# A change to a kernel

A Trainium2 kernel in Tile for eight cores. Each change is traced through the code before it is run; then its result is given, and at the end why.

## The inputs

From the reference program:

~~~python
kernel_name = 'mk_adj_preln_d4_adj_r2_de08dc'
~~~

The reference program's inputs, by name, type and shape, before any split over the cores:

~~~text
x: bfloat16 [8, 1024, 256]
adj: bfloat16 [1024, 1024]
L0_gnn_weight: bfloat16 [256, 256]
L0_gnn_bias: bfloat16 [256]
L1_gnn_weight: bfloat16 [256, 256]
L1_gnn_bias: bfloat16 [256]
L2_gnn_w_qkv: bfloat16 [256, 768]
L2_gnn_w_proj: bfloat16 [256, 256]
L2_gnn_b_proj: bfloat16 [256]
L2_gnn_ln_gamma: bfloat16 [256]
L2_gnn_ln_beta: bfloat16 [256]
L3_gnn_Wq: bfloat16 [256, 256]
L3_gnn_bq: bfloat16 [256]
L3_gnn_Wk: bfloat16 [256, 256]
L3_gnn_bk: bfloat16 [256]
L3_gnn_Wv: bfloat16 [256, 256]
L3_gnn_bv: bfloat16 [256]
L3_gnn_Wo: bfloat16 [256, 256]
L3_gnn_bo: bfloat16 [256]
~~~

## The kernel

This version passes the check below.

~~~python
from concourse import mybir
import concourse.bass as bass
from concourse.masks import make_identity
F32 = mybir.dt.float32
BF = mybir.dt.bfloat16
AF = mybir.ActivationFunctionType
ALU = mybir.AluOpType
AX = mybir.AxisListType
NT = 8
H2 = 512
SCALE = 32.0 ** -0.5
LAG = 3
def input_shard_spec():
    return {"x": (("core_a", "core_b", "hbm"), None, None)}
def kernel(tc, ins, outs):
    nc = tc.nc
    with (
        tc.sbuf_pool(name="c", bufs=1) as c,
        tc.sbuf_pool(name="w", bufs=2) as w,
        tc.sbuf_pool(name="pp", bufs=3) as pp,
        tc.psum_pool(name="ps", bufs=3) as ps,
        tc.psum_pool(name="po", bufs=1) as po,
    ):
        nc.scalar.preload_act_table_set("natural_log_exp_and_others")
        def const(shape, dt, name, tag=None, bufs=1):
            return c.tile(shape, dt, name=name, tag=tag or name, bufs=bufs)
        x_bf = const([128, NT, 256], BF, "x_bf")
        nc.sync.dma_start(out=x_bf[:], in_=ins["x"][0].rearrange("(p t) d -> p t d", t=NT))
        adj = const([128, NT, 1024], BF, "adj", "A")
        adj_src = ins["adj"][:, :].rearrange("(p t) m -> p t m", t=NT)
        for t in range(NT):
            (nc.scalar if t % 2 == 0 else nc.sync).dma_start(out=adj[:, t, :], in_=adj_src[:, t, :])
        ident = const([128, 128], BF, "ident")
        make_identity(nc, ident[:])
        ones = const([128, 128], BF, "ones")
        nc.gpsimd.memset(ones[:], 1.0)
        zeros = const([128, 512], BF, "zeros")
        nc.vector.memset(zeros[:], 0.0)
        eps = const([128, 1], F32, "eps")
        nc.gpsimd.memset(eps[:], 1e-5)
        def load_w(name, ncols):
            t_ = const([128, 2, ncols], BF, "W" + name)
            nc.sync.dma_start(out=t_[:], in_=ins[name][:, :].rearrange("(k p) o -> p k o", p=128))
            return t_
        def load_bc(name):
            t_ = const([128, 256], BF, "B" + name)
            nc.sync.dma_start(out=t_[:], in_=ins[name][:].unsqueeze(0).broadcast_to([128, 256]))
            return t_
        def load_row(name):
            t_ = const([1, 256], BF, "R" + name)
            nc.sync.dma_start(out=t_[:], in_=ins[name][:].unsqueeze(0))
            return t_
        def load_col(name):
            t_ = const([128, 2], BF, "C" + name)
            nc.sync.dma_start(out=t_[:], in_=ins[name][:].rearrange("(k p) -> p k", p=128))
            f_ = const([128, 2], F32, "F" + name)
            nc.gpsimd.tensor_copy(f_[:], t_[:])
            return f_
        W0 = load_w("L0_gnn_weight", 256)
        b0 = load_row("L0_gnn_bias")
        W1 = load_w("L1_gnn_weight", 256)
        b1 = load_bc("L1_gnn_bias")
        Wqkv = load_w("L2_gnn_w_qkv", 768)
        Wp = load_w("L2_gnn_w_proj", 256)
        bp = load_row("L2_gnn_b_proj")
        gam = load_bc("L2_gnn_ln_gamma")
        bet = load_bc("L2_gnn_ln_beta")
        Wq = load_w("L3_gnn_Wq", 256)
        Wk = load_w("L3_gnn_Wk", 256)
        Wv = load_w("L3_gnn_Wv", 256)
        Wo = load_w("L3_gnn_Wo", 256)
        bq = load_col("L3_gnn_bq")
        bk = load_col("L3_gnn_bk")
        bv = load_row("L3_gnn_bv")
        bo = load_row("L3_gnn_bo")
        def psum(dt=F32):
            return ps.tile([128, 2, 512 if dt == F32 else 1024], dt, name="S", tag="S")
        def ln_coeffs(srcs, tag, rowscale=None):
            n = len(srcs)
            st = w.tile([128, n, 6], F32, name="st" + tag)
            mv = w.tile([128, n, 2], F32, name="mv" + tag)
            for i in range(n):
                nc.vector.bn_stats(st[:, i, :], srcs[i])
            for i in range(n):
                nc.vector.bn_aggr(mv[:, i, :], st[:, i, :])
            rs = w.tile([128, n], F32, name="rs" + tag)
            nc.scalar.activation(rs[:], mv[:, :, 1], AF.Ln, bias=eps[:])
            nc.scalar.activation(rs[:], rs[:], AF.Exp, scale=-0.5)
            if rowscale is not None:
                nc.vector.tensor_tensor(rs[:], rs[:], rowscale, op=ALU.mult)
            nb = w.tile([128, n], F32, name="nb" + tag)
            nc.vector.scalar_tensor_tensor(nb[:], mv[:, :, 0], -1.0, rs[:], op0=ALU.mult, op1=ALU.mult)
            return rs, nb
        def ln_relu(src, dst, hf, rowscale=None, steady=False):
            ts = range(hf * 4, hf * 4 + 4)
            rs, nb = ln_coeffs([src[:, t, :] for t in ts], "h", None if rowscale is None else rowscale[:, hf * 4 : hf * 4 + 4])
            for i, t in enumerate(ts):
                sc, bi = rs[:, i : i + 1], nb[:, i : i + 1]
                if steady:
                    eng = nc.gpsimd if i % 2 else nc.vector
                    eng.tensor_scalar(dst[:, t, :], src[:, t, :], sc, bi, op0=ALU.mult, op1=ALU.add)
                elif i % 2 == 0:
                    nc.scalar.activation(dst[:, t, :], src[:, t, :], AF.Relu, scale=sc, bias=bi)
                else:
                    nc.vector.tensor_scalar(dst[:, t, :], src[:, t, :], sc, bi, op0=ALU.mult, op1=ALU.add)
                    nc.vector.tensor_scalar(dst[:, t, :], dst[:, t, :], 0.0, None, op0=ALU.max)
        evac_i = [0]
        def evac(dst, src, both=True):
            evac_i[0] += 1
            if both and evac_i[0] % 2:
                nc.scalar.activation(dst, src, AF.Copy)
            else:
                nc.vector.tensor_copy(dst, src)
        h0 = const([128, NT, 256], BF, "h0", "hh", 2)
        adjT = const([128, NT, 1024], BF, "adjT")
        deg = const([128, NT], F32, "deg")
        maskT = const([128, NT, 1024], BF, "maskT", "M")
        amx = const([128, NT], F32, "amx")
        ET = const([128, NT, 1024], BF, "ET")
        x1 = const([128, NT, 256], F32, "x1", "xx", 2)
        x1b = x1
        h1 = const([128, NT, 256], BF, "h1", "hh", 2)
        x2 = const([128, NT, 256], F32, "x2", "xx", 2)
        x2b = x2
        rdeg = const([128, NT], F32, "rdeg")
        dpos = const([128, NT], F32, "dpos")
        def transpose_adj(t0):
            tp = psum(BF)
            for a in range(2):
                blk = adj[:, t0 + a, :].rearrange("p (q s) -> p s q", s=NT)
                for s in range(NT):
                    nc.tensor.transpose(tp[:, a, s * 128 : (s + 1) * 128], blk[:, s, :], ident[:])
            return tp
        def adj_evac(t0, tp):
            for a in range(2):
                t = t0 + a
                dst, src = adjT[:, :, t * 128 : (t + 1) * 128], tp[:, a, :].rearrange("p (s q) -> p s q", s=NT)
                if a == 0:
                    nc.scalar.activation(dst, src, AF.Copy)
                else:
                    nc.vector.tensor_copy(dst, src)
        def degree(t):
            junk = w.tile([128, 1024], BF, name="junk", tag="df")
            nc.scalar.activation(junk[:], adj[:, t, :], AF.Copy, accum_out=deg[:, t : t + 1])
        def row_max():
            n = 512
            src = adj
            while n >= 64:
                nc.vector.tensor_tensor(ET[:, :, 0:n], src[:, :, 0:n], src[:, :, n : 2 * n], op=ALU.max)
                src = ET
                n //= 2
            nc.vector.reduce_max(amx[:].unsqueeze(2), ET[:, :, 0:64], axis=AX.X)
        def mask_rows(t):
            nc.vector.tensor_scalar(maskT[:, t, :], adjT[:, t, :], 0.0, None, op0=ALU.not_equal)
        def e_diff(t):
            nc.vector.tensor_scalar(adj[:, t, :], adj[:, t, :], amx[:, t : t + 1], None, op0=ALU.subtract)
        def e_rows(t):
            tp = po.tile([128, 1024], BF, name="O" if t % 2 else "Z")
            blk = adj[:, t, :].rearrange("p (q s) -> p s q", s=NT)
            for s in range(NT):
                nc.tensor.transpose(tp[:, s * 128 : (s + 1) * 128], blk[:, s, :], ident[:])
            nc.scalar.activation(ET[:, :, t * 128 : (t + 1) * 128], tp[:].rearrange("p (s q) -> p s q", s=NT), AF.Exp, scale=1e9)
        def y_mm(yp, h, nh, ms, ds=(0, 1)):
            for d in ds:
                for m in ms:
                    nc.tensor.matmul(
                        yp[:, d, :], lhsT=h[:, m, d * 128 : (d + 1) * 128], rhs=adjT[:, m, nh * H2 : (nh + 1) * H2],
                        start=(m == 0), stop=(m == NT - 1),
                    )
        def y_evac(yp, act=False):
            yT = w.tile([128, 2, 512], BF, name="yT")
            if act:
                nc.scalar.activation(yT[:, 0, :], yp[:, 0, :], AF.Copy)
            else:
                nc.vector.tensor_copy(yT[:, 0, :], yp[:, 0, :])
            nc.scalar.activation(yT[:, 1, :], yp[:, 1, :], AF.Copy)
            return yT
        def gconv_z(yT, W, nh, brow):
            zp = psum()
            for i in range(4):
                o_ = zp[:, i // 2, (i % 2) * 256 : (i % 2 + 1) * 256]
                for d in range(2):
                    nc.tensor.matmul(o_, lhsT=yT[:, d, i * 128 : (i + 1) * 128], rhs=W[:, d, :], start=(d == 0), stop=(d == 1 and brow is None))
                if brow is not None:
                    nc.tensor.matmul(o_, lhsT=ones[0:1, :], rhs=brow[0:1, :], start=False, stop=True)
            return zp
        def fin0(nh, zp):
            for a in range(2):
                t = nh * 4 + a * 2
                nc.vector.tensor_tensor(
                    x1[:, t : t + 2, :].rearrange("p t d -> p (t d)"), zp[:, a, :], x_bf[:, t : t + 2, :].rearrange("p t d -> p (t d)"), op=ALU.add
                )
        def fin1(nh, zp):
            for i in range(4):
                t = nh * 4 + i
                nc.vector.scalar_tensor_tensor(
                    x2[:, t, :], zp[:, i // 2, (i % 2) * 256 : (i % 2 + 1) * 256], rdeg[:, t : t + 1], x1b[:, t, :], op0=ALU.mult, op1=ALU.add
                )
        def ln1(hf):
            ln_relu(x1, h1, hf, rowscale=rdeg)
            for t in range(hf * 4, hf * 4 + 4):
                nc.gpsimd.tensor_tensor(x1b[:, t, :], x1[:, t, :], b1[:], op=ALU.add)
        def qkv(hbuf, T, nh, wq, wk, wv, cols, bvrow, relu, both):
            hT, QT, KT, V = T
            ns = slice(nh * H2, (nh + 1) * H2)
            def do_t():
                tp = psum(BF)
                for d in range(2):
                    for i in range(4):
                        nc.tensor.transpose(tp[:, d, i * 128 : (i + 1) * 128], hbuf[:, nh * 4 + i, d * 128 : (d + 1) * 128], ident[:])
                for d in range(2):
                    if relu:
                        nc.vector.tensor_scalar(hT[:, d, ns], tp[:, d, 0:512], 0.0, None, op0=ALU.max)
                    else:
                        evac(hT[:, d, ns], tp[:, d, 0:512], both)
            def do_qk(dst, wt, bi):
                qp = psum()
                for g in range(2):
                    for d in range(2):
                        nc.tensor.matmul(qp[:, g, :], lhsT=wt(d)[:, g * 128 : (g + 1) * 128], rhs=hT[:, d, ns], start=(d == 0), stop=(d == 1))
                    if cols is None:
                        evac(dst[:, g, ns], qp[:, g, :], both)
                    else:
                        nc.vector.tensor_scalar(dst[:, g, ns], qp[:, g, :], cols[bi][:, g : g + 1], None, op0=ALU.add)
            def do_v():
                vp = psum()
                for i in range(4):
                    t = nh * 4 + i
                    o_ = vp[:, i // 2, (i % 2) * 256 : (i % 2 + 1) * 256]
                    for d in range(2):
                        nc.tensor.matmul(o_, lhsT=hT[:, d, t * 128 : (t + 1) * 128], rhs=wv(d), start=(d == 0), stop=(d == 1 and bvrow is None))
                    if bvrow is not None:
                        nc.tensor.matmul(o_, lhsT=ones[0:1, :], rhs=bvrow[0:1, :], start=False, stop=True)
                for a in range(2):
                    evac(V[:, nh * 4 + a * 2 : nh * 4 + a * 2 + 2, :].rearrange("p t d -> p (t d)"), vp[:, a, :], both)
            return [do_t, lambda: do_qk(KT, wk, 1), lambda: do_qk(QT, wq, 0), do_v]
        def qkv_tiles(tag):
            return (
                const([128, 2, 1024], BF, "hT" + tag, "hT", 1), const([128, 2, 1024], BF, "QT" + tag, "QT", 2),
                const([128, 2, 1024], BF, "KT" + tag, "KT", 2), const([128, NT, 256], BF, "V" + tag, "V", 2),
            )
        h2 = const([128, NT, 256], BF, "h2", "hh", 2)
        T2 = qkv_tiles("2")
        side = []
        unit_i = [0]
        def qkv2(hf):
            return qkv(h2, T2, hf, lambda d: Wqkv[:, d, 0:256], lambda d: Wqkv[:, d, 256:512], lambda d: Wqkv[:, d, 512:768], None, None, False, True)
        ET_ = mybir.EngineType
        with tc.manual_schedule(engines={ET_.PE, ET_.DVE, ET_.Activation}):
            warm = psum()
            for i in range(8):
                nc.tensor.matmul(warm[:, i % 2, :], lhsT=ones[:], rhs=zeros[:], start=True, stop=True)
            tps = [transpose_adj(0)]
            ln_relu(x_bf, h0, 0)
            adj_evac(0, tps[0])
            tps.append(transpose_adj(2))
            ln_relu(x_bf, h0, 1)
            adj_evac(2, tps[1])
            for t in (4, 6):
                adj_evac(t, transpose_adj(t))
            for t in range(5):
                degree(t)
            yp0, yp1 = psum(), psum()
            y_mm(yp0, h0, 0, range(8))
            row_max()
            yT0 = y_evac(yp0)
            y_mm(yp1, h0, 1, range(8), (0,))
            for t in range(5, 8):
                degree(t)
            zp0 = gconv_z(yT0, W0, 0, b0)
            nc.vector.tensor_scalar(dpos[:], deg[:], 0.0, None, op0=ALU.is_gt)
            nc.vector.tensor_scalar(rdeg[:], deg[:], 1e-18, None, op0=ALU.max)
            nc.scalar.activation(rdeg[:], rdeg[:], AF.Ln)
            nc.scalar.activation(rdeg[:], rdeg[:], AF.Exp, scale=-0.5)
            nc.vector.tensor_tensor(rdeg[:], rdeg[:], dpos[:], op=ALU.mult)
            for t in range(0, 4):
                e_diff(t)
            fin0(0, zp0)
            y_mm(yp1, h0, 1, range(8), (1,))
            yT1 = y_evac(yp1, True)
            ln1(0)
            zp1 = gconv_z(yT1, W0, 1, b0)
            e_rows(0)
            yps = [psum(), psum()]
            for nh in range(2):
                y_mm(yps[nh], h1, nh, range(4))
            fin0(1, zp1)
            ln1(1)
            y_mm(yps[0], h1, 0, range(4, 8))
            y_mm(yps[1], h1, 1, range(4, 8))
            for t in range(4, NT):
                e_diff(t)
            e_rows(1)
            for t in range(NT):
                mask_rows(t)
            yT0 = y_evac(yps[0])
            zp0 = gconv_z(yT0, W1, 0, None)
            yT1 = y_evac(yps[1], True)
            fin1(0, zp0)
            zp1 = gconv_z(yT1, W1, 1, None)
            ln_relu(x2, h2, 0)
            fin1(1, zp1)
            for t in range(2, NT):
                e_rows(t)
            fs = qkv2(0)
            fs[0]()
            fs[1]()
            fs[2]()
            ln_relu(x2, h2, 1)
            fs[3]()
        for i, f in enumerate(qkv2(1)):
            side.append((1 + 2 * i, f))
        for t in range(NT):
            nc.gpsimd.tensor_tensor(x2b[:, t, :], x2[:, t, :], bet[:], op=ALU.add)
        x3 = const([128, NT, 256], F32, "x3", "xx", 2)
        h3 = const([128, NT, 256], BF, "h3", "hh", 2)
        T3 = qkv_tiles("3")
        def proj(OT, Wt, brow, nt):
            op_ = psum()
            res = []
            for i in range(nt):
                o_ = op_[:, i // 2, (i % 2) * 256 : (i % 2 + 1) * 256]
                for g in range(2):
                    nc.tensor.matmul(o_, lhsT=OT[:, g, i * 128 : (i + 1) * 128], rhs=Wt[:, g, :], start=(g == 0), stop=False)
                nc.tensor.matmul(o_, lhsT=ones[0:1, :], rhs=brow[0:1, :], start=False, stop=True)
                res.append(o_)
            return res
        def tail2(t0, nt, OT):
            u0 = unit_i[0]
            side.append((u0 + 3, lambda: tail2_a(t0, nt, OT)))
            fs = qkv(h3, T3, t0 // 4, lambda d: Wq[:, d, :], lambda d: Wk[:, d, :], lambda d: Wv[:, d, :], (bq, bk), bv, True, False)
            for i, f in enumerate(fs):
                side.append((u0 + 10 + i, f))
        def tail2_a(t0, nt, OT):
            hf = t0 // 4
            ops = proj(OT, Wp, bp, nt)
            rs, nb = ln_coeffs(ops, "t")
            s1 = w.tile([128, 4, 256], F32, name="s1", bufs=1)
            u = w.tile([128, 4, 256], BF, name="u", bufs=1)
            for i in range(nt):
                nc.vector.tensor_scalar(u[:, i, :], ops[i], rs[:, i : i + 1], nb[:, i : i + 1], op0=ALU.mult, op1=ALU.add)
                nc.vector.tensor_tensor(s1[:, i, :], ops[i], x2b[:, t0 + i, :], op=ALU.add)
                eng = nc.gpsimd if i % 2 else nc.vector
                eng.tensor_tensor(u[:, i, :], u[:, i, :], gam[:], op=ALU.mult)
                eng.tensor_tensor(x3[:, t0 + i, :], s1[:, i, :], u[:, i, :], op=ALU.add)
            ln_relu(x3, h3, hf, steady=True)
        everyB = []
        def tail3(t0, nt, OT):
            side.append((unit_i[0] + 3, lambda: tail3_a(t0, nt, OT)))
        def tail3_a(t0, nt, OT):
            ops = proj(OT, Wo, bo, nt)
            mine = w.tile([128, nt, 256], BF, name="mine%d" % nt)
            for i in range(nt):
                nc.vector.tensor_tensor(mine[:, i, :], ops[i], x3[:, t0 + i, :], op=ALU.add)
            if t0 == 0:
                every = const([128, 8, nt * 256], BF, "everyA", "A")
            else:
                if t0 == 4:
                    everyB.append(const([128, 2, 8, 512], BF, "everyB", "M"))
                every = everyB[0][:, t0 // 2 - 2]
            with tc.collective(replica_groups=[list(range(8))], shared_outs=[every[:]], sems=1) as cc:
                (recv,) = cc.sems
                cc.remote_dma_broadcast_einops(
                    every[:], mine[:].rearrange("p a b -> p (a b)"), remote_sem=recv, repeat="R p f -> S p R f"
                )
                cc.wait_inc(recv, 16, acquire=[every[:]])
            dst = outs[0][:, :, :].rearrange("r (p t) d -> p r t d", t=NT)
            for r in range(8):
                (nc.sync if r % 2 else nc.scalar).dma_start(
                    out=dst[:, r, t0 : t0 + nt, :].rearrange("p t d -> p (t d)"), in_=every[:, r, :],
                )
        class Pass:
            def __init__(self, T, mask, tail, t0, nt, g, shared):
                self.__dict__.update(locals())
                self.cnt = 0
                self.O = None
        backlog = []
        def emit_exp(ps_, kts, hp):
            hT, QT, KT, V = ps_.T
            q0, nq = ps_.t0 * 128, ps_.nt * 128
            g = ps_.g
            S = psum()
            for jj in range(2):
                j = hp * 2 + jj
                sl = slice(32 * j, 32 * j + 32)
                for ki, kt in enumerate(kts):
                    nc.tensor.matmul(
                        S[:, jj, ki * nq : (ki + 1) * nq], lhsT=KT[sl, g, kt * 128 : (kt + 1) * 128], rhs=QT[sl, g, q0 : q0 + nq],
                        start=True, stop=True,
                    )
            P = pp.tile([128, 2, 512], BF, name="P")
            nc.scalar.activation(P[:], S[:], AF.Exp, scale=SCALE)
            PM = pp.tile([128, 2, 512], BF, name="PM", bufs=14)
            if len(kts) == 1:
                mk = ps_.mask[:, kts[0], q0 : q0 + nq].unsqueeze(1).broadcast_to([128, 2, nq])
                nc.vector.tensor_tensor(PM[:], P[:], mk, op=ALU.mult)
            else:
                mk = ps_.mask[:, kts[0] : kts[-1] + 1, q0 : q0 + nq]
                for jj in range(2):
                    nc.vector.tensor_tensor(
                        PM[:, jj, :].rearrange("p (k q) -> p k q", k=len(kts)), P[:, jj, :].rearrange("p (k q) -> p k q", k=len(kts)),
                        mk, op=ALU.mult,
                    )
            return PM
        def emit_pv(ps_, kts, PMs):
            hT, QT, KT, V = ps_.T
            nq = ps_.nt * 128
            if ps_.O is None:
                ps_.O = po.tile([128, 512], F32, name="O")
                ps_.Z = po.tile([128, 512], F32, name="Z")
            for ki, kt in enumerate(kts):
                for dst, is_o in ((ps_.O, True), (ps_.Z, False)):
                    for j in range(4):
                        hh = ps_.g * 4 + j
                        sl = slice(32 * j, 32 * j + 32)
                        nc.tensor.matmul(
                            dst[sl, 0:nq], lhsT=V[:, kt, hh * 32 : hh * 32 + 32] if is_o else ones[:, 0:32],
                            rhs=PMs[j // 2][:, j % 2, ki * nq : (ki + 1) * nq],
                            start=(ps_.cnt == 0), stop=(ps_.cnt == NT - 1),
                        )
                ps_.cnt += 1
            if ps_.cnt == NT:
                nb_ = nq // 32
                zt = w.tile([128, 512], F32, name="zt", bufs=1)
                rzs = w.tile([128, 16], F32, name="rzs")
                rz = w.tile([128, 512], F32, name="rz")
                nc.vector.transpose(zt[:, 0:nq], ps_.Z[:, 0:nq])
                nc.vector.reciprocal(rzs[:, 0:nb_], zt[:, 0:nq].rearrange("p (b r) -> p b r", r=32)[:, :, 0])
                nc.vector.transpose(rz[:, 0:nq], rzs[:, 0:nb_].unsqueeze(2).broadcast_to([128, nb_, 32]))
                OT = ps_.shared
                nc.vector.tensor_tensor(OT[:, ps_.g, 0:nq], ps_.O[:, 0:nq], rz[:, 0:nq], op=ALU.mult)
                if ps_.g == 1:
                    ps_.tail(ps_.t0, ps_.nt, OT)
        def mk_pair(T, mask, tail, t0, nt):
            OT = w.tile([128, 2, 512], BF, name="OT")
            return [Pass(T, mask, tail, t0, nt, g, OT) for g in range(2)]
        units = []
        def add(ps_, kt_groups):
            for kts in kt_groups:
                units.append((ps_, kts))
        full = [[k] for k in range(8)]
        pairs = [[k, k + 1] for k in range(0, 8, 2)]
        a0, a1 = mk_pair(T2, maskT, tail2, 0, 4)
        add(a0, full[:4]); add(a1, full[:4]); add(a0, full[4:]); add(a1, full[4:])
        a0, a1 = mk_pair(T2, maskT, tail2, 4, 4)
        add(a0, full); add(a1, full)
        a0, a1 = mk_pair(T3, ET, tail3, 0, 4)
        add(a0, full[:4]); add(a1, full[:4]); add(a0, full[4:]); add(a1, full[4:])
        for t0 in (4, 6):
            a0, a1 = mk_pair(T3, ET, tail3, t0, 2)
            add(a0, pairs); add(a1, pairs)
        active = [None]
        step_i = [0]
        hold = [0]
        def drain(limit, most):
            for _ in range(most):
                sel = None
                for i, (ps_, kts, PMs, st) in enumerate(backlog):
                    if active[0] is ps_ or (active[0] is None and step_i[0] >= hold[0]):
                        sel = i
                        break
                if sel is None or backlog[sel][3] > step_i[0] - limit:
                    return False
                ps_, kts, PMs, st = backlog.pop(sel)
                active[0] = ps_
                emit_pv(ps_, kts, PMs)
                if ps_.cnt == NT:
                    active[0] = None
                    hold[0] = step_i[0] + 2
            return True
        def run_side(upto):
            while side and min(s_[0] for s_ in side) <= upto:
                i = min(range(len(side)), key=lambda k: side[k][0])
                side.pop(i)[1]()
        with tc.manual_schedule(engines={mybir.EngineType.PE}):
            for ps_, kts in units:
                PMs = []
                for hp in range(2):
                    run_side(unit_i[0])
                    PMs.append(emit_exp(ps_, kts, hp))
                    unit_i[0] += 1
                backlog.append((ps_, kts, PMs, step_i[0]))
                drain(2, 2)
                step_i[0] += 1
            while backlog:
                hold[0] = 0
                step_i[0] += 8
                drain(0, 1)
            run_side(1 << 30)
~~~

## The check

Each version is built for the chip and then run in the instruction-level simulator with its race detector on. The run must end, and the outputs must be finite and agree with the reference within bounds. A version can fail by a data race, a semaphore race, a deadlock, NaN or inf, wrong values, a read of memory that it has not written, or a refusal by the build. The simulator fills memory that was never written with NaN and refuses most reads of bytes that still belong to an earlier tile. Tile gives a tile its slot at its first write; tiles of one tag take their slots in the order in which the code first writes them, while other ready work may be reordered; a deadlock over slots is found when the kernel is built. The race detector takes semaphore waits and drains, with what follows from them, as order. Queue order serves between TensorE's matmuls and transposes, except in the row-tile case below; on another engine it does not order a compute instruction's write after an earlier compute instruction's read, whatever the distance. It also counts as data races, when nothing orders them, two engines on one PSUM bank and 32-partition quadrant, reads included; two matmuls from different row tiles of one tiling mode into one bank and quadrant; and two Pool instructions in which different Q7 cores both read or both write the same 16 partitions, the cores being counted from each operand's start partition. A wait on an engine's compute instruction covers its earlier compute instructions. Most reads of SBUF or PSUM bytes last written under another tensor's name are refused, padding included.

## Change 1, to the kernel above

~~~diff
--- before.py
+++ after.py
@@ -38,6 +38,8 @@
         nc.vector.memset(zeros[:], 0.0)
         eps = const([128, 1], F32, "eps")
         nc.gpsimd.memset(eps[:], 1e-5)
+        mhalf = const([128, 4], F32, "mhalf")
+        nc.gpsimd.memset(mhalf[:], -0.5)
         def load_w(name, ncols):
             t_ = const([128, 2, ncols], BF, "W" + name)
             nc.sync.dma_start(out=t_[:], in_=ins[name][:, :].rearrange("(k p) o -> p k o", p=128))
@@ -200,39 +202,40 @@
             ln_relu(x1, h1, hf, rowscale=rdeg)
             for t in range(hf * 4, hf * 4 + 4):
                 nc.gpsimd.tensor_tensor(x1b[:, t, :], x1[:, t, :], b1[:], op=ALU.add)
-        def qkv(hbuf, T, nh, wq, wk, wv, cols, bvrow, relu, both):
+        def qkv(hbuf, T, t0, nt, wq, wk, wv, cols, bvrow, relu, both):
             hT, QT, KT, V = T
-            ns = slice(nh * H2, (nh + 1) * H2)
+            n = nt * 128
+            ns = slice(t0 * 128, t0 * 128 + n)
             def do_t():
                 tp = psum(BF)
                 for d in range(2):
-                    for i in range(4):
-                        nc.tensor.transpose(tp[:, d, i * 128 : (i + 1) * 128], hbuf[:, nh * 4 + i, d * 128 : (d + 1) * 128], ident[:])
+                    for i in range(nt):
+                        nc.tensor.transpose(tp[:, d, i * 128 : (i + 1) * 128], hbuf[:, t0 + i, d * 128 : (d + 1) * 128], ident[:])
                 for d in range(2):
                     if relu:
-                        nc.vector.tensor_scalar(hT[:, d, ns], tp[:, d, 0:512], 0.0, None, op0=ALU.max)
+                        nc.vector.tensor_scalar(hT[:, d, ns], tp[:, d, 0:n], 0.0, None, op0=ALU.max)
                     else:
-                        evac(hT[:, d, ns], tp[:, d, 0:512], both)
+                        evac(hT[:, d, ns], tp[:, d, 0:n], both)
             def do_qk(dst, wt, bi):
                 qp = psum()
                 for g in range(2):
                     for d in range(2):
-                        nc.tensor.matmul(qp[:, g, :], lhsT=wt(d)[:, g * 128 : (g + 1) * 128], rhs=hT[:, d, ns], start=(d == 0), stop=(d == 1))
+                        nc.tensor.matmul(qp[:, g, 0:n], lhsT=wt(d)[:, g * 128 : (g + 1) * 128], rhs=hT[:, d, ns], start=(d == 0), stop=(d == 1))
                     if cols is None:
-                        evac(dst[:, g, ns], qp[:, g, :], both)
+                        evac(dst[:, g, ns], qp[:, g, 0:n], both)
                     else:
-                        nc.vector.tensor_scalar(dst[:, g, ns], qp[:, g, :], cols[bi][:, g : g + 1], None, op0=ALU.add)
+                        nc.vector.tensor_scalar(dst[:, g, ns], qp[:, g, 0:n], cols[bi][:, g : g + 1], None, op0=ALU.add)
             def do_v():
                 vp = psum()
-                for i in range(4):
-                    t = nh * 4 + i
+                for i in range(nt):
+                    t = t0 + i
                     o_ = vp[:, i // 2, (i % 2) * 256 : (i % 2 + 1) * 256]
                     for d in range(2):
                         nc.tensor.matmul(o_, lhsT=hT[:, d, t * 128 : (t + 1) * 128], rhs=wv(d), start=(d == 0), stop=(d == 1 and bvrow is None))
                     if bvrow is not None:
                         nc.tensor.matmul(o_, lhsT=ones[0:1, :], rhs=bvrow[0:1, :], start=False, stop=True)
-                for a in range(2):
-                    evac(V[:, nh * 4 + a * 2 : nh * 4 + a * 2 + 2, :].rearrange("p t d -> p (t d)"), vp[:, a, :], both)
+                for a in range(nt // 2):
+                    evac(V[:, t0 + a * 2 : t0 + a * 2 + 2, :].rearrange("p t d -> p (t d)"), vp[:, a, :], both)
             return [do_t, lambda: do_qk(KT, wk, 1), lambda: do_qk(QT, wq, 0), do_v]
         def qkv_tiles(tag):
             return (
@@ -244,7 +247,7 @@
         side = []
         unit_i = [0]
         def qkv2(hf):
-            return qkv(h2, T2, hf, lambda d: Wqkv[:, d, 0:256], lambda d: Wqkv[:, d, 256:512], lambda d: Wqkv[:, d, 512:768], None, None, False, True)
+            return qkv(h2, T2, hf * 4, 4, lambda d: Wqkv[:, d, 0:256], lambda d: Wqkv[:, d, 256:512], lambda d: Wqkv[:, d, 512:768], None, None, False, hf == 0)
         ET_ = mybir.EngineType
         with tc.manual_schedule(engines={ET_.PE, ET_.DVE, ET_.Activation}):
             warm = psum()
@@ -309,7 +312,7 @@
             ln_relu(x2, h2, 1)
             fs[3]()
         for i, f in enumerate(qkv2(1)):
-            side.append((1 + 2 * i, f))
+            side.append((4 + 3 * i, f))
         for t in range(NT):
             nc.gpsimd.tensor_tensor(x2b[:, t, :], x2[:, t, :], bet[:], op=ALU.add)
         x3 = const([128, NT, 256], F32, "x3", "xx", 2)
@@ -317,41 +320,72 @@
         T3 = qkv_tiles("3")
         def proj(OT, Wt, brow, nt):
             op_ = psum()
-            res = []
             for i in range(nt):
                 o_ = op_[:, i // 2, (i % 2) * 256 : (i % 2 + 1) * 256]
                 for g in range(2):
                     nc.tensor.matmul(o_, lhsT=OT[:, g, i * 128 : (i + 1) * 128], rhs=Wt[:, g, :], start=(g == 0), stop=False)
                 nc.tensor.matmul(o_, lhsT=ones[0:1, :], rhs=brow[0:1, :], start=False, stop=True)
-                res.append(o_)
-            return res
+            return [op_]
+        ready = set()
+        def later(*steps):
+            u = unit_i[0]
+            for du, f in steps:
+                u += du
+                side.append((u, f))
+        def ln_stats(srcs, tag):
+            n = len(srcs)
+            st = w.tile([128, n, 6], F32, name="st" + tag)
+            mv = w.tile([128, n, 2], F32, name="mv" + tag)
+            for i in range(n):
+                nc.vector.bn_stats(st[:, i, :], srcs[i])
+            for i in range(n):
+                nc.vector.bn_aggr(mv[:, i, :], st[:, i, :])
+            rs = w.tile([128, n], F32, name="rs" + tag)
+            nc.gpsimd.tensor_scalar(rs[:], mv[:, :, 1], 1e-5, None, op0=ALU.add)
+            nc.gpsimd.tensor_tensor(rs[:], rs[:], mhalf[:, 0:n], op=ALU.pow)
+            return mv, rs
+        def ln_bias(mv, rs, tag):
+            nb = w.tile([128, mv.shape[1]], F32, name="nb" + tag)
+            nc.vector.scalar_tensor_tensor(nb[:], mv[:, :, 0], -1.0, rs[:], op0=ALU.mult, op1=ALU.mult)
+            return nb
         def tail2(t0, nt, OT):
-            u0 = unit_i[0]
-            side.append((u0 + 3, lambda: tail2_a(t0, nt, OT)))
-            fs = qkv(h3, T3, t0 // 4, lambda d: Wq[:, d, :], lambda d: Wk[:, d, :], lambda d: Wv[:, d, :], (bq, bk), bv, True, False)
-            for i, f in enumerate(fs):
-                side.append((u0 + 10 + i, f))
-        def tail2_a(t0, nt, OT):
-            hf = t0 // 4
-            ops = proj(OT, Wp, bp, nt)
-            rs, nb = ln_coeffs(ops, "t")
-            s1 = w.tile([128, 4, 256], F32, name="s1", bufs=1)
-            u = w.tile([128, 4, 256], BF, name="u", bufs=1)
-            for i in range(nt):
-                nc.vector.tensor_scalar(u[:, i, :], ops[i], rs[:, i : i + 1], nb[:, i : i + 1], op0=ALU.mult, op1=ALU.add)
-                nc.vector.tensor_tensor(s1[:, i, :], ops[i], x2b[:, t0 + i, :], op=ALU.add)
-                eng = nc.gpsimd if i % 2 else nc.vector
-                eng.tensor_tensor(u[:, i, :], u[:, i, :], gam[:], op=ALU.mult)
-                eng.tensor_tensor(x3[:, t0 + i, :], s1[:, i, :], u[:, i, :], op=ALU.add)
-            ln_relu(x3, h3, hf, steady=True)
+            k = {}
+            tag = "t%d" % nt
+            def p0():
+                ops = proj(OT, Wp, bp, nt)
+                o = w.tile([128, 4, 256], BF, name="to", bufs=1)[:, 0:nt, :]
+                for a in range(nt // 2):
+                    nc.vector.tensor_copy(o[:, 2 * a : 2 * a + 2, :].rearrange("p t d -> p (t d)"), ops[0][:, a, :])
+                k["mv"], k["rs"] = ln_stats([o[:, i, :] for i in range(nt)], tag)
+                s1 = w.tile([128, 4, 256], F32, name="ts", bufs=1)[:, 0:nt, :]
+                for i in range(nt):
+                    nc.gpsimd.tensor_tensor(s1[:, i, :], o[:, i, :], x2b[:, t0 + i, :], op=ALU.add)
+                k["o"], k["s1"] = o, s1
+            def p1():
+                o, s1, rs = k["o"], k["s1"], k["rs"]
+                nb = ln_bias(k["mv"], rs, tag)
+                for i in range(nt):
+                    nc.vector.tensor_scalar(o[:, i, :], o[:, i, :], rs[:, i : i + 1], nb[:, i : i + 1], op0=ALU.mult, op1=ALU.add)
+                nc.vector.tensor_tensor(o, o, gam[:].unsqueeze(1).broadcast_to([128, nt, 256]), op=ALU.mult)
+                nc.vector.tensor_tensor(x3[:, t0 : t0 + nt, :], s1, o, op=ALU.add)
+                k["mv"], k["rs"] = ln_stats([x3[:, t0 + i, :] for i in range(nt)], tag)
+            def p2():
+                rs = k["rs"]
+                nb = ln_bias(k["mv"], rs, tag)
+                for i in range(nt):
+                    eng = nc.gpsimd if i % 2 else nc.vector
+                    eng.tensor_scalar(h3[:, t0 + i, :], x3[:, t0 + i, :], rs[:, i : i + 1], nb[:, i : i + 1], op0=ALU.mult, op1=ALU.add)
+            fs = qkv(h3, T3, t0, nt, lambda d: Wq[:, d, :], lambda d: Wk[:, d, :], lambda d: Wv[:, d, :], (bq, bk), bv, True, False)
+            later((2, p0), (nt // 2 + 2, p1), (nt // 2 + 2, p2), (2, fs[0]), (1, fs[1]), (1, fs[2]), (1, lambda: (fs[3](), ready.update(range(t0, t0 + nt)))))
         everyB = []
         def tail3(t0, nt, OT):
-            side.append((unit_i[0] + 3, lambda: tail3_a(t0, nt, OT)))
+            later((3, lambda: tail3_a(t0, nt, OT)))
         def tail3_a(t0, nt, OT):
             ops = proj(OT, Wo, bo, nt)
             mine = w.tile([128, nt, 256], BF, name="mine%d" % nt)
-            for i in range(nt):
-                nc.vector.tensor_tensor(mine[:, i, :], ops[i], x3[:, t0 + i, :], op=ALU.add)
+            for a in range(nt // 2):
+                nc.vector.tensor_tensor(mine[:, 2 * a : 2 * a + 2, :].rearrange("p t d -> p (t d)"), ops[0][:, a, :],
+                    x3[:, t0 + 2 * a : t0 + 2 * a + 2, :].rearrange("p t d -> p (t d)"), op=ALU.add)
             if t0 == 0:
                 every = const([128, 8, nt * 256], BF, "everyA", "A")
             else:
@@ -390,17 +424,13 @@
                     )
             P = pp.tile([128, 2, 512], BF, name="P")
             nc.scalar.activation(P[:], S[:], AF.Exp, scale=SCALE)
-            PM = pp.tile([128, 2, 512], BF, name="PM", bufs=14)
-            if len(kts) == 1:
-                mk = ps_.mask[:, kts[0], q0 : q0 + nq].unsqueeze(1).broadcast_to([128, 2, nq])
-                nc.vector.tensor_tensor(PM[:], P[:], mk, op=ALU.mult)
-            else:
-                mk = ps_.mask[:, kts[0] : kts[-1] + 1, q0 : q0 + nq]
-                for jj in range(2):
-                    nc.vector.tensor_tensor(
-                        PM[:, jj, :].rearrange("p (k q) -> p k q", k=len(kts)), P[:, jj, :].rearrange("p (k q) -> p k q", k=len(kts)),
-                        mk, op=ALU.mult,
-                    )
+            PM = pp.tile([128, 2, 512], BF, name="PM", bufs=18)
+            eng = nc.gpsimd if unit_i[0] % 4 == 2 else nc.vector
+            nk = len(kts)
+            mk = ps_.mask[:, kts[0] : kts[-1] + 1, q0 : q0 + nq].unsqueeze(1).broadcast_to([128, 2, nk, nq])
+            eng.tensor_tensor(
+                PM[:].rearrange("p a (k q) -> p a k q", k=nk), P[:].rearrange("p a (k q) -> p a k q", k=nk), mk, op=ALU.mult
+            )
             return PM
         def emit_pv(ps_, kts, PMs):
             hT, QT, KT, V = ps_.T
@@ -423,7 +453,7 @@
                 nb_ = nq // 32
                 zt = w.tile([128, 512], F32, name="zt", bufs=1)
                 rzs = w.tile([128, 16], F32, name="rzs")
-                rz = w.tile([128, 512], F32, name="rz")
+                rz = w.tile([128, 512], F32, name="rz", bufs=1)
                 nc.vector.transpose(zt[:, 0:nq], ps_.Z[:, 0:nq])
                 nc.vector.reciprocal(rzs[:, 0:nb_], zt[:, 0:nq].rearrange("p (b r) -> p b r", r=32)[:, :, 0])
                 nc.vector.transpose(rz[:, 0:nq], rzs[:, 0:nb_].unsqueeze(2).broadcast_to([128, nb_, 32]))
@@ -442,10 +472,12 @@
         pairs = [[k, k + 1] for k in range(0, 8, 2)]
         a0, a1 = mk_pair(T2, maskT, tail2, 0, 4)
         add(a0, full[:4]); add(a1, full[:4]); add(a0, full[4:]); add(a1, full[4:])
-        a0, a1 = mk_pair(T2, maskT, tail2, 4, 4)
-        add(a0, full); add(a1, full)
+        for t0 in (4, 6):
+            a0, a1 = mk_pair(T2, maskT, tail2, t0, 2)
+            add(a0, pairs); add(a1, pairs)
         a0, a1 = mk_pair(T3, ET, tail3, 0, 4)
-        add(a0, full[:4]); add(a1, full[:4]); add(a0, full[4:]); add(a1, full[4:])
+        for ks in (full[:4], full[4:6], full[6:]):
+            add(a0, ks); add(a1, ks)
         for t0 in (4, 6):
             a0, a1 = mk_pair(T3, ET, tail3, t0, 2)
             add(a0, pairs); add(a1, pairs)
@@ -472,15 +504,17 @@
             while side and min(s_[0] for s_ in side) <= upto:
                 i = min(range(len(side)), key=lambda k: side[k][0])
                 side.pop(i)[1]()
-        with tc.manual_schedule(engines={mybir.EngineType.PE}):
+        with tc.manual_schedule(engines={ET_.PE, ET_.DVE, ET_.Activation, ET_.Pool}):
             for ps_, kts in units:
                 PMs = []
                 for hp in range(2):
                     run_side(unit_i[0])
+                    while ps_.T is T3 and not ready.issuperset(kts):
+                        run_side(min(s_[0] for s_ in side))
                     PMs.append(emit_exp(ps_, kts, hp))
                     unit_i[0] += 1
                 backlog.append((ps_, kts, PMs, step_i[0]))
-                drain(2, 2)
+                drain(3, 2)
                 step_i[0] += 1
             while backlog:
                 hold[0] = 0
~~~

### Trace

1. Hunks in order.
 - `mhalf` is a new [128,4] F32 constant, set by Pool to -0.5.
 - `qkv` takes `t0, nt` in place of `nh`; it touches hT, QT, KT, V and PSUM tag S.
 - `qkv2` passes `hf * 4, 4`, and `both` is now `hf == 0`.
 - Second-half QKV side work moves to units 4, 7, 10, 13.
 - `proj` returns the whole PSUM tile. `tail2` becomes p0, p1, p2 and four QKV steps, with new tags `to`, `ts`, and `st/mv/rs/nb` with `t4`/`t2`.
 - `tail3_a` adds two row blocks at once.
 - PM goes from 14 to 18 buffers, with one 4-dimensional multiply, sometimes on Pool. `rz` has one buffer.
 - Units are regrouped, the drain limit is 3, and DVE, Activation and Pool also follow manual order.

2. Space. PSUM is unchanged: three S tiles of two banks plus O and Z make eight banks. SBUF grows, so it is summed in bytes per partition.
 - Pool c: x_bf 4096, A 16384, ident/ones/zeros 1536, eps and mhalf 64, W 10240, B 1536, R 2048, C/F 128, hh 8192, adjT 16384, four small 128, M 16384, ET 16384, xx 16384, hT 4096, QT/KT/V 24576. Sum 138560.
 - Pool w: statistics 1088, df 4096, yT 4096, to 2048, ts 4096, mine4 4096, mine2 2048, zt 2048, rzs 128, rz 2048, OT 4096. Sum 29888.
 - Pool pp: P 6144, PM 18 × 2048 = 36864. Sum 43008.
 - Total 211456. The Trainium skill's SBUF page gives 224 − 16 = 208 KiB, which is 212992. It fits, with a thin margin.

3. Backlog against 18 PM slots (nine units). Does a PM wait for a release that the code places too late?
 - Pair A: steps 0 to 16. Units 0–3 are drained at steps 3–6. Units 4–7 stay while a0 is active; 8, 9, 10, 11 go at 11–14, and hold becomes 16. Unit 16 makes {4–7, 12–16}, exactly nine units. Step 16 then drains 4 and 5. It fits.
 - Pairs B and C stay at six units or fewer.
 - Pair D: 32–35 are gone by step 38. Units 36–39 wait; 40 goes at 43 and 41 at 44. Unit 44 cannot go before 47. After step 46 the backlog is {36–39, 42–46}, nine units. Unit 47 is the tenth, so its PM waits.

4. Following that overflow. At step 47 PE issues both score products of unit 47, then `emit_pv` of 44, whose PM tiles are already written. That frees two slots. Step 48 repeats this with 45, which completes a0 and sets hold to 50. Step 49 drains nothing; its two PM tiles wait. At step 50 the products of unit 50 come before the PV of 36 and 37.
 - P has three slots: 49a, 49b and 50a occupy them. The exponential of 50b stalls, but its score tile already has an S slot, since the earlier three were read out.
 - PE therefore reaches PV 36. Its O and Z were released by DVE work of step 48, queued before PM 49b. PV 36 and 37 free four slots, enough for 49 and 50. Step 51 is one unit over and drains 38 and 39 the same way.

5. Does a slot have to be the oldest one? Under rotation PM would wait for a much later reader. Tile's scheduler allocates from a free pool. The passing code agrees: with 14 slots, its unit 11 coexists with old units 4–7 while 8 has been released, which rotation could not serve. So the overflow resolves.

6. Could side work in that window make PE wait on stalled DVE? `tail2(6, …)` is called at step 34 with `unit_i` 70: p0 72, p1 75, p2 78, QKV 80–83. D's a1 ends at step 53, with `unit_i` 108, so its `tail3_a` is at 111. Units 94 to 103 therefore contain no side function, and no closing edge exists there.

7. Readiness. `tail2(0, …)` is called at `unit_i` 40: 42, 46, 50, 52–55. T3 starts at 64. `tail2(4, …)` is called at 54 and finishes at 67, before unit 40 at 80. Row blocks 6 and 7 finish at 83, before unit 44 at 88. For T2, K, Q and V are emitted at 7, 10, 13, before K blocks 4–7 are used at 16. The hT slot of T2 is last read at 13, before T3 first writes it at 52.

8. Single buffers. A's p1 at 46 finishes with `to` and `ts` before B's p0 at 56; B's p1 at 59 precedes C's at 72. Statistics have two slots: p0 takes one and p1 the next, while `k` drops the old pair after `ln_bias`. OT: C's first write is at step 30 (`unit_i` 62), after A's projection at 42; D's at step 48 follows B's at 56; F's at step 62 follows D's at 111. Each release precedes its wait.

9. New arithmetic. `o` is evacuated from written PSUM: for nt=2 only bank 0 is written, and `range(nt // 2)` reads only that. Bf16 rounding before normalisation is small beside bf16 operands. Pool computes (var + 1e-5)^-0.5 from SBUF: positive base, and `mhalf` is written first. The Trainium skill does not say whether Pool takes `ALU.pow` in a tensor_tensor; this remains a build risk. Pool receives no PSUM operand, since `o`, x2b, rs and x3 are in SBUF.

10. The mask pattern is [128, 2 (step 0), nk, nq]: three free dimensions. The skill's scalar-operand page names the tensor_tensor layout as three 3-D patterns, and the SBUF page keeps partitions out of the step/count pairs. It is legal, and rows for `kts` are consecutive. For pairs 2 × 256 fills all 512 columns, so PM is wholly written. Pool operands start at partition 0 throughout, so core ownership matches.

11. Races. p0's Pool read of `o` precedes p1's DVE overwrite; h3 is written by two engines in different blocks. These are tile accesses, for which Tile emits semaphores. Score row tiles still use separate banks by jj. Projection groups open and close sequentially, on disjoint columns.

12. Collective with ordered engines. Each core computes `mine` and sends before `wait_inc`; output DMAs on Activation come after it. No core's send depends on its own wait for the same exchange. The builder's handling of a collective inside Pool manual order is not printed.

13. Weighing. The riskiest access is PM of units 49 and 50, two units beyond capacity; PE's arrival at PV 36 with three P slots and a free S slot closes it. Left over are the thin SBUF margin, Pool pow and the collective inside Pool manual order, none shown to fail. The forecast is a pass.

Verdict before the run: it passes the check (chance of passing: 74 in 100).

### Result

The version passed the check.

## Why change 1 passed

A near version read memory that it had not written, or went out of bounds:

~~~text
concourse.bass_interp.WorkerFailure: Worker process crashed during simulation: 1 (exit code 1), 2 (exit code 1), 3 (exit code 1), 4 (exit code 1), 5 (exit code 1), 6 (exit code 1), 7 (exit code 1), 8 (exit code 1)
Worker 1 raised RuntimeError: Attempt to read data for sbuf tensor KT3_718 (id: 88) accessed memory that's uninitialized
(The other workers' errors are in this exception's `raised`, and on stderr.)
~~~

From that version to this one (the hunks that bear on the fault; 4 others are left out):

~~~diff
--- before.py
+++ after.py
@@ -327,4 +327,5 @@
                 nc.tensor.matmul(o_, lhsT=ones[0:1, :], rhs=brow[0:1, :], start=False, stop=True)
             return [op_]
+        ready = set()
         def later(*steps):
             u = unit_i[0]
@@ -376,5 +377,5 @@
                     eng.tensor_scalar(h3[:, t0 + i, :], x3[:, t0 + i, :], rs[:, i : i + 1], nb[:, i : i + 1], op0=ALU.mult, op1=ALU.add)
             fs = qkv(h3, T3, t0, nt, lambda d: Wq[:, d, :], lambda d: Wk[:, d, :], lambda d: Wv[:, d, :], (bq, bk), bv, True, False)
-            later((3, p0), (4, p1), (4, p2), (3, fs[0]), (1, fs[1]), (1, fs[2]), (1, fs[3]))
+            later((2, p0), (nt // 2 + 2, p1), (nt // 2 + 2, p2), (2, fs[0]), (1, fs[1]), (1, fs[2]), (1, lambda: (fs[3](), ready.update(range(t0, t0 + nt)))))
         everyB = []
         def tail3(t0, nt, OT):
@@ -476,5 +477,6 @@
             add(a0, pairs); add(a1, pairs)
         a0, a1 = mk_pair(T3, ET, tail3, 0, 4)
-        add(a0, full[:4]); add(a1, full[:4]); add(a0, full[4:]); add(a1, full[4:])
+        for ks in (full[:4], full[4:6], full[6:]):
+            add(a0, ks); add(a1, ks)
         for t0 in (4, 6):
             a0, a1 = mk_pair(T3, ET, tail3, t0, 2)
@@ -508,4 +510,6 @@
                 for hp in range(2):
                     run_side(unit_i[0])
+                    while ps_.T is T3 and not ready.issuperset(kts):
+                        run_side(min(s_[0] for s_ in side))
                     PMs.append(emit_exp(ps_, kts, hp))
                     unit_i[0] += 1
~~~

The easiest place to break is the T3 score product that reads KT for row blocks 6 and 7, which only the last `tail2(6, …)` produces. Recounted with `drain(3, 2)`, that tail is called in step 34 with `unit_i` 70.

In the near version `later((3, p0), (4, p1), (4, p2), (3, fs[0]), (1, fs[1]), …)` gives 73, 77, 81, 84, 85. `add(a0, full[4:])` puts block 6 in unit 42, whose first half runs at `unit_i` 84. `run_side(84)` has run `fs[0]` but not the KT writer `fs[1]`. The product is therefore emitted before any write of those columns. That fits the message on `KT3_718`; the pairing with block 6 is likely, as the message names only the tensor.

The passing version counts 72, 75, 78, 80, 81, 82, 83, and `for ks in (full[:4], full[4:6], full[6:])` moves block 6 to unit 44, at 88. `while ps_.T is T3 and not ready.issuperset(kts)` is the guard. By this count it never has to fire: blocks 0–3 are ready at 55 before 64, 4–5 at 67 before 80, 6–7 at 83 before 88.

The deciding rule comes from the check and the message: a matmul such as this score product that reads unwritten memory fails in the simulator. A read emitted ahead of its writer has no earlier write to wait for.

On a chip. No chip run of this version is shown, and a pass in the simulator leaves that open.

The trace in hindsight. The forecast was right. Step 7 decided it: "Row blocks 6 and 7 finish at 83, before unit 44 at 88" is exactly the margin the near version lacked. It did not mention the `ready` loop.

Step 3 is false in "Pairs B and C stay at six units or fewer": while B's units are emitted the backlog is nine at step 16, eight at 17 and seven at 18, before draining. None exceeds eighteen PM tiles, so nothing follows.

Step 13 ranked PM slots riskiest; the near run points to KT. The PM count itself (eleven units at step 50 against nine) recounts correctly.

The pass settles for build and simulator Pool's `ALU.pow`, the SBUF total and a collective under Pool manual order. Step 12 left that last one open, and step 5 rested on the free-pool reading of slots.

To carry over. When a change reschedules producers by unit counts, compute for each consumer's first unit the count at which its writer is emitted, above all for the last row blocks; a write emitted after its read cannot protect it.
